# A change to a kernel

A Trainium2 kernel in Tile for eight cores. Each change is traced through the code before it is run; then its result is given, and at the end why.

## The inputs

From the reference program:

~~~python
kernel_name = 'mk_recurrent_d1_jaxref_r8_5b6736'
_drawn_inputs = setup_float32
def setup_float32(seed: int=0):
    np.random.seed(seed)
    _w = jnp.asarray
    def _L0_attn_setup():
        import jax, jax.numpy as jnp
        import numpy as np
        N_HEAD = 16
        PAGE_SIZE = 32
        ROPE_THETA = 10000.0
        def _rope_tables(T, D, dtype):
            inv = 1.0 / ROPE_THETA ** (np.arange(0, D, 2, dtype=np.float32) / D)
            ang = np.outer(np.arange(T, dtype=np.float32), inv)
            return (jnp.asarray(np.cos(ang), dtype), jnp.asarray(np.sin(ang), dtype))
        def _apply_rope(x, cos, sin):
            x1 = x[..., 0::2]
            x2 = x[..., 1::2]
            c = cos[None, :, None, :]
            s = sin[None, :, None, :]
            out = jnp.stack([x1 * c - x2 * s, x1 * s + x2 * c], axis=-1)
            return out.reshape(x.shape)
        key = jax.random.key(0)
        ks = jax.random.split(key, 6)
        B, T, E = (2, 256, 128)
        L = E // 2
        sc = lambda fan: 1.0 / np.sqrt(fan)
        return {'x': jax.random.normal(ks[0], (B, T, E), jnp.float32), 'wq': jax.random.normal(ks[1], (E, E), jnp.float32) * sc(E), 'w_down': jax.random.normal(ks[2], (E, L), jnp.float32) * sc(E), 'wk_up': jax.random.normal(ks[3], (L, E), jnp.float32) * sc(L), 'wv_up': jax.random.normal(ks[4], (L, E), jnp.float32) * sc(L), 'wo': jax.random.normal(ks[5], (E, E), jnp.float32) * sc(E)}
    _L0_attn_in = _L0_attn_setup()
    def _L0_ffn_setup():
        import jax, jax.numpy as jnp
        import numpy as np
        B, F, D, H, E, K = (4, 256, 128, 256, 8, 2)
        key = jax.random.key(0)
        ks = jax.random.split(key, 9)
        sc = lambda k, shape, fan_in: jax.random.normal(k, shape, jnp.float32) * fan_in ** (-0.5)
        return {'x': jax.random.normal(ks[0], (B, F, D), jnp.float32), 'rw1': sc(ks[1], (D, D), D), 'rb1': jnp.zeros((D,), jnp.float32), 'rw2': sc(ks[2], (D, E), D), 'rb2': jnp.zeros((E,), jnp.float32), 'ew1': sc(ks[3], (E, D, H), D), 'eb1': jnp.zeros((E, H), jnp.float32), 'ew2': sc(ks[4], (E, H, D), H), 'eb2': jnp.zeros((E, D), jnp.float32)}
    _L0_ffn_in = _L0_ffn_setup()
    _d = {'L0_attn_x': _L0_attn_in['x'], 'L0_attn_wq': _L0_attn_in['wq'], 'L0_attn_w_down': _L0_attn_in['w_down'], 'L0_attn_wk_up': _L0_attn_in['wk_up'], 'L0_attn_wv_up': _L0_attn_in['wv_up'], 'L0_attn_wo': _L0_attn_in['wo'], 'L0_ffn_rw1': _L0_ffn_in['rw1'], 'L0_ffn_rb1': _L0_ffn_in['rb1'], 'L0_ffn_rw2': _L0_ffn_in['rw2'], 'L0_ffn_rb2': _L0_ffn_in['rb2'], 'L0_ffn_ew1': _L0_ffn_in['ew1'], 'L0_ffn_eb1': _L0_ffn_in['eb1'], 'L0_ffn_ew2': _L0_ffn_in['ew2'], 'L0_ffn_eb2': _L0_ffn_in['eb2']}
    _x0 = _d['L0_attn_x']
    _d['L0_attn_x'] = jax.random.normal(jax.random.fold_in(jax.random.key(0), 1), (8, 512, 128), dtype=_x0.dtype)
    del _x0
    return _d
def setup_float32(seed=0):
    import zlib
    import numpy as np
    out = dict(_drawn_inputs(seed))
    spreads = {'L0_ffn_rb1': (0.0, 0.65),
     'L0_ffn_rb2': (0.0, 0.52),
     'L0_ffn_eb1': (0.0, 0.8),
     'L0_ffn_eb2': (0.0, 0.8)}
    factors = {}
    for name, (base, spread) in spreads.items():
        noise = np.random.default_rng([zlib.crc32(name.encode()), seed]).standard_normal(out[name].shape)
        drawn = base * np.exp(spread * noise) if base else spread * noise
        out[name] = jnp.asarray(drawn.astype(out[name].dtype))
    for name, factor in factors.items():
        out[name] = (out[name] * factor).astype(out[name].dtype)
    return out
def setup_inputs():
    return {k: jnp.asarray(v).astype(jnp.bfloat16) for k, v in setup_float32(0).items()}
~~~

## The kernel

This version passes the check below.

~~~python
from contextlib import ExitStack
import ml_dtypes
import numpy as np
from concourse import bass, masks, mybir
from concourse.replica_groups import get_dma_mask_from_physical, logical_to_physical_core_id
F32 = mybir.dt.float32
BF16 = mybir.dt.bfloat16
I32 = mybir.dt.int32
U32 = mybir.dt.uint32
ACT = mybir.ActivationFunctionType
ALU = mybir.AluOpType
AX = mybir.AxisListType
ENG = mybir.EngineType
T, E, H, D = 512, 128, 16, 8
L = 64
NE, HID = 8, 256
NT = T // 128
PAGE = 32
BIG = 1.0e30
EPS = 1e-5
SCALE = float(1.0 / np.sqrt(8.0))
SAFE = 75.0
FULL = [list(range(8))]
POOL_KZ = (8, 9, 10, 11, 12, 13, 14, 15)
def input_shard_spec():
    return {"L0_attn_x": (("core_a", "core_b", "hbm"), None, None)}
def _tables():
    bf = ml_dtypes.bfloat16
    inv = 1.0 / 10000.0 ** (np.arange(0, D, 2, dtype=np.float32) / D)
    ang = np.outer(np.arange(T, dtype=np.float32), inv)
    cos, sin = np.cos(ang), np.sin(ang)
    f = np.arange(128)
    pair = (f % D) // 2
    ropec = cos[:, pair].T
    ropes = sin[:, pair].T * np.where(f % 2 == 0, -1.0, 1.0)[:, None]
    rope = np.concatenate([ropec, ropes], axis=1)
    page = np.arange(T) // PAGE
    ext = np.zeros((128, 2, T), np.float32)
    hmask = np.zeros((128, H), np.float32)
    for half, base in ((0, 64), (1, 0)):
        ext[base:base + 8, 0] = 1.0
        for p in range(16):
            ext[base + 8 + p, 0] = page == p
            ext[base + 8 + p, 1] = np.where(page < p, -BIG, 0.0)
        for j in range(8):
            h = half * 8 + j
            hmask[h * 8:h * 8 + 8, h] = 1.0
            hmask[base + j, h] = 1.0
            hmask[base + 8:base + 24, h] = 1.0
    bo = np.zeros((128, H), np.float32)
    bo[f, f // D] = 1.0
    small = np.concatenate([hmask, bo, np.tile(np.arange(8, dtype=np.float32), (128, 1))], axis=1)
    return rope.astype(bf), ext.reshape(128, 2 * T).astype(bf), small.astype(np.float32)
def kernel(tc, ins, outs):
    nc = tc.nc
    out = outs[0]
    g = {k.replace("L0_attn_", "").replace("L0_ffn_", "f_"): v for k, v in ins.items()}
    rope_d, ext_d, small_d = [nc.inline_tensor(t, name=n) for t, n in zip(_tables(), ("c_rope", "c_ext", "c_small"))]
    V, S, P, G = nc.vector, nc.scalar, nc.gpsimd, nc.tensor
    with tc.sbuf_pool(name="cst", bufs=1) as cst, \
            tc.sbuf_pool(name="pp", bufs=4) as pp, \
            tc.sbuf_pool(name="wk", bufs=2) as wk, \
            tc.psum_pool(name="psA", bufs=1) as psA, \
            tc.psum_pool(name="psY", bufs=1) as psY, \
            tc.psum_pool(name="psV", bufs=2) as psV:
        def sb(shape, dt, name):
            return cst.tile(shape, dt, name=name)
        recv = [sb([64, 7, 2, 128], BF16, f"recv{i}") for i in range(NT)]
        with ExitStack() as late, tc.manual_schedule(engines={ENG.PE, ENG.Activation, ENG.DVE, ENG.Pool, ENG.SP}):
            x_sb = sb([128, NT, E], BF16, "x_sb")
            xs = g["x"][0].rearrange("(j p) e -> p j e", p=128)
            nc.sync.dma_start(out=x_sb[:, 0:2], in_=xs[:, 0:2])
            S.dma_start(out=x_sb[:, 2:4], in_=xs[:, 2:4])
            wd = sb([128, L], BF16, "wd")
            nc.sync.dma_start(out=wd[:], in_=g["w_down"][:, :])
            rw1 = sb([128, 128], BF16, "rw1")
            nc.sync.dma_start(out=rw1[:], in_=g["f_rw1"][:, :])
            ew1 = [sb([128, 2, HID], BF16, f"ew1_{i}") for i in range(4)]
            def ld_ew1(i, eng):
                eng.dma_start(out=ew1[i][:], in_=g["f_ew1"][2 * i:2 * i + 2].rearrange("e d h -> d e h"))
            ld_ew1(0, S)
            wkv = sb([64, 2, 128], BF16, "wkv")
            nc.sync.dma_start(out=wkv[:, 0], in_=g["wk_up"][:, :])
            rope = sb([128, 2, T], BF16, "rope")
            nc.sync.dma_start(out=rope[:], in_=rope_d[:, :].rearrange("p (c t) -> p c t", c=2))
            nc.sync.dma_start(out=wkv[:, 1], in_=g["wv_up"][:, :])
            wq = sb([128, 128], BF16, "wq")
            nc.sync.dma_start(out=wq[:], in_=g["wq"][:, :])
            for i in (1, 2, 3):
                ld_ew1(i, nc.sync)
            kq = sb([128, 4, T], BF16, "kq")
            kx = (kq[:, 0], kq[:, 2])
            qx = (kq[:, 1], kq[:, 3])
            fr = (slice(0, 64), slice(64, 128))
            extv = ext_d[:, :].rearrange("p (c t) -> p c t", c=2)
            nc.sync.dma_start(out=kq[64:128, 0:2], in_=extv[64:128])
            nc.sync.dma_start(out=kq[0:64, 2:4], in_=extv[0:64])
            ew2 = [sb([128, 4, 2, 128], BF16, f"ew2_{i}") for i in range(2)]
            for i in range(2):
                nc.sync.dma_start(out=ew2[i][:], in_=g["f_ew2"][4 * i:4 * i + 4].rearrange("e (c p) d -> p e c d", p=128))
            eb2 = sb([NE, 128], BF16, "eb2")
            nc.sync.dma_start(out=eb2[:], in_=g["f_eb2"][:, :])
            wo = sb([128, 128], BF16, "wo")
            nc.sync.dma_start(out=wo[:], in_=g["wo"][:, :])
            x_pm = sb([128, NT, E], BF16, "x_pm")
            for b in range(2):
                nc.sync.dma_start(out=x_pm[64 * b:64 * b + 64], in_=g["x"][0].rearrange("(j a b) e -> b a j e", a=64, b=2)[b])
            ident = sb([128, 128], BF16, "ident")
            masks.make_identity(nc, ident[:])
            bias_in = sb([17, 128], BF16, "bias_in")
            P.dma_start(out=bias_in[0:16], in_=g["f_eb1"][:, :].rearrange("e (c p) -> (e c) p", p=128))
            P.dma_start(out=bias_in[16:17], in_=g["f_rb1"][:].rearrange("(o p) -> o p", o=1))
            rw2 = sb([128, NE], BF16, "rw2")
            P.dma_start(out=rw2[:], in_=g["f_rw2"][:, :])
            rb2 = sb([128, NE], BF16, "rb2")
            P.dma_start(out=rb2[:], in_=g["f_rb2"][:].partition_broadcast(128))
            small = sb([128, 40], F32, "small")
            P.dma_start(out=small[:], in_=small_d[:, :])
            hmask = small[:, 0:16]
            bo = small[:, 16:32]
            iota8 = small[:, 32:40]
            wz = sb([128, T], BF16, "wz")
            epsb = sb([128, 1], F32, "epsb")
            scr = sb([128, 1], F32, "scr")
            V.memset(wz[:], 0.0)
            V.memset(epsb[:], EPS)
            for r in recv[0:2]:
                V.memset(r[:], 0.0)
            wt = psY.tile([128, T], F32, name="warm", tag="y")
            def filler(n=1, w=T):
                for _ in range(n):
                    G.matmul(wt[:, 0:w], wz[:, 0:128], wz[:, 0:w], start=True, stop=True)
            filler(5)
            xn = sb([128, NT, E], BF16, "xn")
            stats = sb([128, NT, 6], F32, "stats")
            mv = sb([128, NT, 2], F32, "mv")
            rstd = sb([128, NT], F32, "rstd")
            xnT = sb([128, T], BF16, "xnT")
            tps = [psV.tile([128, 2, 128], BF16, name="tp", tag="v") for _ in range(2)]
            def ln_stats(hf):
                for j in (2 * hf, 2 * hf + 1):
                    V.bn_stats(out=stats[:, j], in_=x_sb[:, j])
                for j in (2 * hf, 2 * hf + 1):
                    V.bn_aggr(out=mv[:, j], in_=stats[:, j])
                sl = slice(2 * hf, 2 * hf + 2)
                S.activation(rstd[:, sl], mv[:, sl, 1], ACT.Sqrt, bias=epsb[:])
            def ln_apply(hf):
                sl = slice(2 * hf, 2 * hf + 2)
                V.reciprocal(rstd[:, sl], rstd[:, sl])
                for j in (2 * hf, 2 * hf + 1):
                    V.tensor_scalar(xn[:, j], x_sb[:, j], mv[:, j, 0:1], rstd[:, j:j + 1], ALU.subtract, ALU.mult)
                for j in (2 * hf, 2 * hf + 1):
                    G.transpose(tps[hf][:, j - 2 * hf], xn[:, j], ident[:])
            with tc.psum_pool(name="psI", bufs=3) as psI:
                ln_stats(0)
                wdp = psI.tile([64, 128], BF16, name="wdp", tag="i")
                G.transpose(wdp[:], wd[:], ident[:])
                wdT = sb([64, 128], BF16, "wdT")
                S.copy(wdT[:], wdp[:])
                filler(2)
                ln_stats(1)
                wcp = psI.tile([128, 128], F32, name="wcp", tag="i")
                G.matmul(wcp[:], wdT[:], wkv[:, 0], start=True, stop=True)
                wkvc = sb([128, 2, 128], BF16, "wkvc")
                filler(1, 128)
                S.activation(scr[:], epsb[:], ACT.Silu)
                S.copy(wkvc[:, 0], wcp[:])
                ln_apply(0)
                filler(1, 256)
                ln_apply(1)
                filler(1, 256)
                btp = psI.tile([128, 17], BF16, name="btp", tag="i")
                G.transpose(btp[:], bias_in[:], ident[0:17, 0:17])
                for hf in range(2):
                    V.tensor_copy(xnT[:, 256 * hf:256 * hf + 256], tps[hf][:].rearrange("p a b -> p (a b)"))
                bT = sb([128, 17], F32, "bT")
                V.tensor_copy(bT[:], btp[:])
            wqs = sb([128, 64, 2], BF16, "wqs")
            wks = sb([128, 64, 2], BF16, "wks")
            def swap(dst, src):
                sv = src.rearrange("p (i two) -> p i two", two=2)
                P.tensor_copy(dst[:, :, 0], sv[:, :, 1])
                P.tensor_copy(dst[:, :, 1], sv[:, :, 0])
            rh = sb([128, T], BF16, "rh")
            hT = [sb([128, 2, T], BF16, f"hT{e}") for e in range(NE)]
            Pz = sb([128, 2, 8, 128], BF16, "Pz")
            xnTd = sb([128, 8, 2, 64], BF16, "xnTd")
            vrep = sb([128, 8, 8, 2, D + 1], BF16, "vrep")
            kz = sb([128, 8, 8, 2, 64], BF16, "kz")
            amax = sb([128, 2], F32, "amax")
            gate = sb([128, NT, NE], F32, "gate")
            gt2 = sb([128, NT, NE], F32, "gt2")
            gbf = sb([128, NT, NE], BF16, "gbf")
            gT = sb([NE, T], BF16, "gT")
            gB = sb([128, NE, T], BF16, "gB")
            gd = nc.dram_tensor("gates_rows", [NE, T], BF16)
            rt = {}
            def rot_mm(w, wt_, which):
                p = psV.tile([128, T], F32, name="p", tag="v")
                G.matmul(p[:], wt_, xnT[:], start=True, stop=True)
                t = wk.tile([128, T], BF16, name=f"t{which}")
                rt[w, which] = (p, t)
            def rot_mul(w, which):
                p, t = rt[w, which]
                V.tensor_mul(t[:], p[:], rope[:, which])
            def rot_max(w):
                V.tensor_reduce(amax[:, w:w + 1], rt[w, 0][0][:], AX.X, ALU.max, apply_absolute_value=True)
            def rot_add(w):
                (_, t1), (_, t2) = rt[w, 0], rt[w, 1]
                V.tensor_add(kq[fr[0], w], t1[fr[0]], t2[fr[0]])
            def rot_add_pool(w):
                (_, t1), (_, t2) = rt[w, 0], rt[w, 1]
                P.tensor_add(kq[fr[1], 2 + w], t1[fr[1]], t2[fr[1]])
            def kzmul(h):
                eng = P if h in POOL_KZ else V
                eng.tensor_scalar(kz[:, h // 2, :, h % 2], kx[h // 8].rearrange("p (c k) -> p c k", k=64), hmask[:, h:h + 1], None, ALU.mult)
            with tc.psum_pool(name="psF", bufs=4) as psF:
                rps = psV.tile([128, T], F32, name="rps", tag="v")
                G.matmul(rps[:], rw1[:], xnT[:], start=True, stop=True)
                def ffn1(e):
                    ps = [psF.tile([128, T], F32, name="ffps", tag="f") for _ in range(2)]
                    for c in range(2):
                        G.matmul(ps[c][:], ew1[e // 2][:, e % 2, 128 * c:128 * c + 128], xnT[:], start=True, stop=True)
                    for c in range(2):
                        S.activation(hT[e][:, c], ps[c][:], ACT.Silu, bias=bT[:, 2 * e + c:2 * e + c + 1])
                S.activation(rh[:], rps[:], ACT.Silu, bias=bT[:, 16:17])
                P.memset(vrep[:], 0.0)
                P.memset(vrep[0:64, :, :, 0, D:D + 1], 1.0)
                P.memset(vrep[64:128, :, :, 1, D:D + 1], 1.0)
                swap(wks, wkvc[:, 0])
                swap(wqs, wq[:])
                P.memset(Pz[:, :, :, 0:64], 0.0)
                for hh in range(2):
                    P.tensor_copy(xnTd[:, :, hh], xnT[:].rearrange("p (c k) -> p c k", k=64))
                rot_mm(0, wkvc[:, 0], 0)
                ffn1(0)
                rot_mm(0, wks[:].rearrange("p a b -> p (a b)"), 1)
                rot_mul(0, 0)
                lgp = psA.tile([128, NT, NE], F32, name="lgp", tag="a")
                for j in range(NT):
                    G.matmul(lgp[:, j], rh[:, 128 * j:128 * j + 128], rw2[:], start=True, stop=True)
                lg = sb([128, NT, NE], F32, "lg")
                V.tensor_tensor(lg[:], lgp[:], rb2[:].unsqueeze(1).to_broadcast([128, NT, NE]), ALU.add)
                ffn1(1)
                mx = sb([128, NT, 8], F32, "mx")
                mi = sb([128, NT, 8], U32, "mi")
                dd = sb([128, NT], F32, "dd")
                mif = sb([128, NT, 2], F32, "mif")
                w01 = sb([128, NT, 2], F32, "w01")
                for j in range(NT):
                    V.max(mx[:, j], lg[:, j])
                V.tensor_sub(dd[:], mx[:, :, 0], mx[:, :, 1])
                for j in range(NT):
                    V.max_index(mi[:, j], mx[:, j], lg[:, j])
                V.tensor_copy(mif[:], mi[:, :, 0:2])
                S.activation(dd[:], dd[:], ACT.Tanh, scale=0.5)
                P.tensor_scalar(w01[:, :, 0], dd[:], 0.5, 0.5, ALU.mult, ALU.add)
                P.tensor_scalar(w01[:, :, 1], dd[:], -0.5, 0.5, ALU.mult, ALU.add)
                rot_mul(0, 1)
                for k, dst in ((0, gate), (1, gt2)):
                    V.tensor_tensor(dst[:], iota8.unsqueeze(1).to_broadcast([128, NT, NE]), mif[:, :, k:k + 1].to_broadcast([128, NT, NE]), ALU.is_equal)
                for k, dst in ((0, gate), (1, gt2)):
                    P.tensor_mul(dst[:], dst[:], w01[:, :, k:k + 1].to_broadcast([128, NT, NE]))
                P.tensor_add(gbf[:], gate[:], gt2[:])
                rot_add_pool(0)
                for r in recv[2:4]:
                    P.memset(r[:], 0.0)
                rot_max(0)
                rot_add(0)
                wcp2 = psA.tile([128, 128], F32, name="wcp2", tag="a")
                G.matmul(wcp2[:], wdT[:], wkv[:, 1], start=True, stop=True)
                V.tensor_copy(wkvc[:, 1], wcp2[:])
                ffn1(2)
                filler()
                ffn1(3)
                rot_mm(1, wqs[:].rearrange("p a b -> p (a b)"), 1)
                ffn1(4)
                rot_mm(1, wq[:], 0)
                gtp = psA.tile([NE, NT, 128], BF16, name="gtp", tag="a")
                for j in range(NT):
                    G.transpose(gtp[:, j], gbf[:, j], ident[:])
                V.tensor_copy(gT[:], gtp[:].rearrange("e j t -> e (j t)"))
                yps = psY.tile([128, T], F32, name="yps", tag="y")
                G.matmul(yps[:], ident[:], xnT[:], start=True, stop=False)
                nc.sync.dma_start(out=gd[:, :], in_=gT[:])
                for e2 in range(4):
                    nc.sync.dma_start(out=gB[:, 2 * e2:2 * e2 + 2], in_=gd[2 * e2:2 * e2 + 2, :].partition_broadcast(128))
                rot_mul(1, 1)
                rot_mul(1, 0)
                rot_add_pool(1)
                rot_max(1)
                sq = sb([128, 2], F32, "sq")
                V.tensor_mul(sq[:], amax[:], amax[:])
                rot_add(1)
                G.matmul(yps[:], eb2[:], gT[:], start=False, stop=False)
                vr = [psV.tile([128, 4, 128], F32, name="vr", tag="v") for _ in range(2)]
                def vrep_mm(c4):
                    for c in range(4):
                        G.matmul(vr[c4][:, c], xnTd[:, 4 * c4 + c].rearrange("p a b -> p (a b)"), wkvc[:, 1], start=True, stop=True)
                def vrep_out(c4):
                    for hh in range(2):
                        rows = slice(64 * hh, 64 * hh + 64)
                        V.tensor_copy(vrep[rows, 4 * c4:4 * c4 + 4, :, hh, 0:D], vr[c4][rows].rearrange("p c (g two d) -> p c g two d", two=2, d=D)[:, :, :, hh])
                ffn1(5)
                ffn1(6)
                bps = psA.tile([1, 2, H], F32, name="bps", tag="a")
                for w in range(2):
                    G.matmul(bps[:, w], sq[:, w:w + 1], bo, start=True, stop=True)
                vrep_mm(0)
                vrep_mm(1)
                bsb = sb([1, 2, H], F32, "bsb")
                bpr = sb([1, H], F32, "bpr")
                bmx = sb([1, 1], F32, "bmx")
                flag = sb([1, 1], I32, "flag")
                kzmul(0)
                V.tensor_copy(bsb[:], bps[:])
                kzmul(1)
                V.tensor_mul(bpr[:], bsb[:, 0], bsb[:, 1])
                kzmul(2)
                V.tensor_reduce(bmx[:], bpr[:], AX.X, ALU.max)
                kzmul(3)
                V.tensor_scalar(flag[:], bmx[:], float((SAFE / SCALE) ** 2), None, ALU.is_le)
                for h in POOL_KZ:
                    kzmul(h)
                ffn1(7)
                for _ in range(2):
                    G.matmul(yps[:], wz[:, 0:128], wz[:], start=False, stop=False)
            def gating(e):
                V.tensor_mul(hT[e][:], hT[e][:], gB[:, e].unsqueeze(1).to_broadcast([128, 2, T]))
            def ffn2(e, cs=(0, 1)):
                for c in cs:
                    G.matmul(yps[:], ew2[e // 4][:, e % 4, c], hT[e][:, c], start=False, stop=(e == NE - 1 and c == 1))
            cc = late.enter_context(tc.collective(replica_groups=FULL, shared_outs=[r[:] for r in recv], sems=NT))
            with tc.psum_pool(name="psS", bufs=2) as psS:
                safe = nc.values_load(flag[:], min_val=0, max_val=1)
                with tc.If(safe < 1):
                    mt = sb([128, NT, 128], BF16, "mt")
                    V.memset(mt[:], 0.0)
                    for h2 in range(8):
                        half, base = h2 // 4, 64 * (1 - h2 // 4)
                        km = [wk.tile([128, T], BF16, name=f"km{u}") for u in range(2)]
                        for u in range(2):
                            V.tensor_scalar(km[u][:], kx[half], hmask[:, 2 * h2 + u:2 * h2 + u + 1], None, ALU.mult)
                        for j in range(NT):
                            ps = psS.tile([128, 2, T], F32, name="mxps", tag="s")
                            for u in range(2):
                                G.matmul(ps[:, u], qx[half][:, 128 * j:128 * j + 128], km[u][:], start=True, stop=True)
                            c0 = base + (2 * h2) % 8
                            V.tensor_reduce(mt[:, j, c0:c0 + 2], ps[:], AX.X, ALU.max, negate=True)
                    mtp = psA.tile([128, NT, 128], BF16, name="mtp", tag="a")
                    for j in range(NT):
                        G.transpose(mtp[:, j], mt[:, j], ident[:])
                    for i, base in ((0, 64), (1, 0)):
                        V.tensor_copy(qx[i][base:base + 8], mtp[base:base + 8].rearrange("p a b -> p (a b)"))
                wo2 = sb([128, 128], BF16, "wo2")
                P.tensor_scalar(wo2[:], wo[:], 0.5, None, ALU.mult)
                units = []
                blocks = [(qb, gi, c) for gi in range(8) for qb in (3, 2) for c in range(2 * qb + 1)]
                units += [("b", blocks[c0:c0 + 8]) for c0 in range(0, len(blocks), 8)]
                units += [("h", [(qb, gi, 2 * qb + 1) for qb in (3, 2) for gi in range(8)])]
                for qb in (1, 0):
                    blocks = [(qb, gi, c) for c in range(2 * qb + 1) for gi in range(8)]
                    units += [("b", blocks[c0:c0 + 8]) for c0 in range(0, len(blocks), 8)]
                    units += [("h", [(qb, gi, 2 * qb + 1) for gi in range(8)])]
                def scores(u):
                    kind, blocks = u
                    n, off = (128, 0) if kind == "b" else (64, 64)
                    sc = psS.tile([128, len(blocks), n], F32, name="sc", tag="s")
                    for i, (qb, gi, c) in enumerate(blocks):
                        G.matmul(sc[:, i], kz[:, gi, c].rearrange("p a b -> p (a b)"), qx[gi // 4][:, 128 * qb + off:128 * qb + 128], start=True, stop=True)
                    return sc
                pzi = [0]
                def softexp(u, sc):
                    kind, blocks = u
                    if kind == "b":
                        pt = pp.tile([128, 8, 128], BF16, name="P")
                        S.activation(pt[:], sc[:], ACT.Exp, scale=SCALE)
                        return [pt[:, i] for i in range(8)]
                    n = len(blocks) // 8
                    k = pzi[0] % 2
                    pzi[0] += n
                    dst = Pz[:, k:k + n].rearrange("p a g q -> p (a g) q")
                    S.activation(dst[:, :, 64:128], sc[:], ACT.Exp, scale=SCALE)
                    return [Pz[:, k + i // 8, i % 8] for i in range(len(blocks))]
                avs = {}
                def attend(u, pts):
                    done = []
                    for (qb, gi, c), pt in zip(u[1], pts):
                        if qb not in avs:
                            avs[qb] = psV.tile([128, H, D + 1], F32, name="av", tag="v")
                            G.matmul(avs[qb][:].rearrange("p h d -> p (h d)"), wz[:, 0:128], wz[:, 0:H * (D + 1)], start=True, stop=False)
                        last = c == 2 * qb + 1 and gi == 7
                        G.matmul(avs[qb][:, 2 * gi:2 * gi + 2].rearrange("p h d -> p (h d)"), pt, vrep[:, c, gi].rearrange("p h d -> p (h d)"), start=False, stop=last)
                        if last:
                            done.append(qb)
                    return done
                Gs = sb([128, NT, 128], BF16, "Gs")
                def tail_a(qb, av):
                    rec = wk.tile([128, H], F32, name="rec")
                    V.reciprocal(rec[:], av[:, :, D])
                    at = wk.tile([128, H, D], BF16, name="at")
                    V.tensor_tensor(at[:], av[:, :, 0:D], rec[:].unsqueeze(2).to_broadcast([128, H, D]), ALU.mult)
                    return at
                def tail_b(at):
                    atp = psA.tile([128, 128], BF16, name="atp", tag="a")
                    G.transpose(atp[:], at[:].rearrange("p h d -> p (h d)"), ident[:])
                    atT = wk.tile([128, 128], BF16, name="atT")
                    V.tensor_copy(atT[:].rearrange("p (b a) -> p a b", b=2), atp[:].rearrange("p (a b) -> p a b", b=2))
                    return atT
                ots = [sb([128, 128], BF16, f"ot{qb}") for qb in range(NT)]
                def tail_c(qb, atT):
                    sp = psY.tile([128, 128], F32, name="sp", tag="y")
                    G.matmul(sp[:], atT[:], wo2[:], start=True, stop=True)
                    ob = wk.tile([128, 128], F32, name="ob")
                    V.tensor_mul(ob[:], sp[:], Gs[:, qb])
                    V.tensor_add(ots[qb][:], ob[:], x_pm[:, qb])
                sched = {}
                def at_step(i, f):
                    sched.setdefault(i, []).append(f)
                box = {}
                def g_tanh():
                    th = sb([128, T], F32, "th")
                    S.activation(th[:], yps[:], ACT.Tanh, scale=0.5)
                    gt = sb([128, T], BF16, "gt")
                    def even_odd(t, b):
                        return t[:].rearrange("p (j a b) -> p b j a", j=NT, b=2)[:, b]
                    for b in range(2):
                        V.scalar_tensor_tensor(gt[:].rearrange("p (j b a) -> p b j a", j=NT, b=2)[:, b], even_odd(th, b), 1.0, even_odd(yps, b), ALU.add, ALU.mult)
                    box["gt"] = gt
                def g_back():
                    gps = psA.tile([128, NT, 128], BF16, name="gps", tag="a")
                    for j in range(NT):
                        G.transpose(gps[:, j], box["gt"][:, 128 * j:128 * j + 128], ident[:])
                    V.tensor_copy(Gs[:], gps[:])
                for c4 in range(2):
                    vrep_out(c4)
                for e in range(3):
                    gating(e)
                kzmul(4)
                kzmul(5)
                gating(3)
                kzmul(6)
                kzmul(7)
                for e in range(4, NE):
                    gating(e)
                tiles = {0: scores(units[0]), 1: scores(units[1])}
                ffn2(0)
                todo = [(e, c) for e in range(1, NE) for c in range(2)]
                where = [0, 1, 2, 3, 3, 4, 5, 5, 6, 7, 7, 8, 9, 9]
                for k, (e, c) in zip(where, todo):
                    at_step(k, lambda e=e, c=c: ffn2(e, (c,)))
                at_step(10, g_tanh)
                post = {12: [g_back]}
                n = len(units)
                def bstep(qb, at):
                    box[qb] = tail_b(at)
                plan = {3: ((13, 0), (14, 0)), 2: ((13, 1), (14, 1)), 1: ((17, 0), (17, 0))}
                for i, u in enumerate(units):
                    pts = softexp(u, tiles.pop(i))
                    if i + 2 < n:
                        tiles[i + 2] = scores(units[i + 2])
                    for f in sched.get(i, []):
                        f()
                    done = attend(u, pts)
                    for f in post.get(i, []):
                        f()
                    for qb in done:
                        at = tail_a(qb, avs[qb])
                        if i == n - 1:
                            bstep(qb, at)
                            tail_c(qb, box[qb])
                            continue
                        (bi, bp), (ci, cp) = plan[qb]
                        (post if bp else sched).setdefault(bi, []).append(lambda qb=qb, at=at: bstep(qb, at))
                        (post if cp else sched).setdefault(ci, []).append(lambda qb=qb: tail_c(qb, box[qb]))
            for arm in tc.SwitchCoreId([ENG.Pool], n=128):
                rank = arm.logical % 8
                base = arm.logical - rank
                root = logical_to_physical_core_id(base)
                if rank:
                    mask = get_dma_mask_from_physical(arm.pa.phys, root)
                    for qi, qb in enumerate((3, 2, 1, 0)):
                        for b in range(2):
                            cc.remote_dma(recv[qb][:, rank - 1, b], ots[qb][64 * b:64 * b + 64], remote_sem=cc.sems[qi], pid=root % 8, routing_id=arm.pa.rid, dma_engine_mask=mask)
                else:
                    total = 2 * sum(get_dma_mask_from_physical(logical_to_physical_core_id(base + r), root).bit_count() for r in range(1, 8))
                    cc.wait_entry_barrier(synchronizes=[r[:] for r in recv])
                    for qi, qb in enumerate((3, 2, 1, 0)):
                        cc.wait_inc(cc.sems[qi], total, acquire=[recv[qb][:]])
            for qb in (3, 2, 1, 0):
                rows = slice(128 * qb, 128 * qb + 128)
                for b in range(2):
                    S.dma_start(out=out[0, rows, :].rearrange("(a b) f -> b a f", b=2)[b], in_=ots[qb][64 * b:64 * b + 64])
                nc.sync.dma_start(out=out[1:8, rows, :].rearrange("r (a b) f -> a r (b f)", b=2), in_=recv[qb][:].rearrange("a r b f -> a r (b f)"))
~~~

## The check

Each version is built for the chip and then run in the instruction-level simulator with its race detector on. The run must end, and the outputs must be finite and agree with the reference within bounds. A version can fail by a data race, a semaphore race, a deadlock, NaN or inf, wrong values, a read of memory that it has not written, or a refusal by the build. The simulator fills memory that was never written with NaN and refuses most reads of bytes that still belong to an earlier tile. Tile gives a tile its slot at its first write; tiles of one tag take their slots in the order in which the code first writes them, while other ready work may be reordered; a deadlock over slots is found when the kernel is built. The race detector takes semaphore waits and drains, with what follows from them, as order. Queue order serves between TensorE's matmuls and transposes, except in the row-tile case below; on another engine it does not order a compute instruction's write after an earlier compute instruction's read, whatever the distance. It also counts as data races, when nothing orders them, two engines on one PSUM bank and 32-partition quadrant, reads included; two matmuls from different row tiles of one tiling mode into one bank and quadrant; and two Pool instructions in which different Q7 cores both read or both write the same 16 partitions, the cores being counted from each operand's start partition. A wait on an engine's compute instruction covers its earlier compute instructions. Most reads of SBUF or PSUM bytes last written under another tensor's name are refused, padding included.

## Change 1, to the kernel above

~~~diff
--- before.py
+++ after.py
@@ -65,7 +65,7 @@
             tc.psum_pool(name="psV", bufs=2) as psV:
         def sb(shape, dt, name):
             return cst.tile(shape, dt, name=name)
-        recv = [sb([64, 7, 2, 128], BF16, f"recv{i}") for i in range(NT)]
+        recv = [sb([64, 8, 2, 128], BF16, f"recv{i}") for i in range(NT)]
         with ExitStack() as late, tc.manual_schedule(engines={ENG.PE, ENG.Activation, ENG.DVE, ENG.Pool, ENG.SP}):
             x_sb = sb([128, NT, E], BF16, "x_sb")
             xs = g["x"][0].rearrange("(j p) e -> p j e", p=128)
@@ -124,8 +124,10 @@
             scr = sb([128, 1], F32, "scr")
             V.memset(wz[:], 0.0)
             V.memset(epsb[:], EPS)
-            for r in recv[0:2]:
-                V.memset(r[:], 0.0)
+            def clear(eng, t):
+                eng.memset(t[:].rearrange("a r b f -> a (r b f)").bitcast(F32), 0.0)
+            for i in range(3):
+                clear(V, recv[i])
             wt = psY.tile([128, T], F32, name="warm", tag="y")
             def filler(n=1, w=T):
                 for _ in range(n):
@@ -193,7 +195,6 @@
             gbf = sb([128, NT, NE], BF16, "gbf")
             gT = sb([NE, T], BF16, "gT")
             gB = sb([128, NE, T], BF16, "gB")
-            gd = nc.dram_tensor("gates_rows", [NE, T], BF16)
             rt = {}
             def rot_mm(w, wt_, which):
                 p = psV.tile([128, T], F32, name="p", tag="v")
@@ -232,6 +233,7 @@
                 P.memset(Pz[:, :, :, 0:64], 0.0)
                 for hh in range(2):
                     P.tensor_copy(xnTd[:, :, hh], xnT[:].rearrange("p (c k) -> p c k", k=64))
+                clear(P, recv[3])
                 rot_mm(0, wkvc[:, 0], 0)
                 ffn1(0)
                 rot_mm(0, wks[:].rearrange("p a b -> p (a b)"), 1)
@@ -263,28 +265,27 @@
                     P.tensor_mul(dst[:], dst[:], w01[:, :, k:k + 1].to_broadcast([128, NT, NE]))
                 P.tensor_add(gbf[:], gate[:], gt2[:])
                 rot_add_pool(0)
-                for r in recv[2:4]:
-                    P.memset(r[:], 0.0)
                 rot_max(0)
                 rot_add(0)
-                wcp2 = psA.tile([128, 128], F32, name="wcp2", tag="a")
-                G.matmul(wcp2[:], wdT[:], wkv[:, 1], start=True, stop=True)
-                V.tensor_copy(wkvc[:, 1], wcp2[:])
                 ffn1(2)
                 filler()
                 ffn1(3)
-                rot_mm(1, wqs[:].rearrange("p a b -> p (a b)"), 1)
-                ffn1(4)
-                rot_mm(1, wq[:], 0)
                 gtp = psA.tile([NE, NT, 128], BF16, name="gtp", tag="a")
                 for j in range(NT):
                     G.transpose(gtp[:, j], gbf[:, j], ident[:])
                 V.tensor_copy(gT[:], gtp[:].rearrange("e j t -> e (j t)"))
+                for e in range(NE):
+                    nc.sync.dma_start(out=gB[:, e], in_=gT[e:e + 1, :].unsqueeze(1).to_broadcast([1, 128, T]))
+                for h in range(3):
+                    kzmul(h)
+                rot_mm(1, wqs[:].rearrange("p a b -> p (a b)"), 1)
+                ffn1(4)
+                rot_mm(1, wq[:], 0)
+                wcp2 = psA.tile([128, 128], F32, name="wcp2", tag="a")
+                G.matmul(wcp2[:], wdT[:], wkv[:, 1], start=True, stop=True)
+                V.tensor_copy(wkvc[:, 1], wcp2[:])
                 yps = psY.tile([128, T], F32, name="yps", tag="y")
                 G.matmul(yps[:], ident[:], xnT[:], start=True, stop=False)
-                nc.sync.dma_start(out=gd[:, :], in_=gT[:])
-                for e2 in range(4):
-                    nc.sync.dma_start(out=gB[:, 2 * e2:2 * e2 + 2], in_=gd[2 * e2:2 * e2 + 2, :].partition_broadcast(128))
                 rot_mul(1, 1)
                 rot_mul(1, 0)
                 rot_add_pool(1)
@@ -301,6 +302,11 @@
                     for hh in range(2):
                         rows = slice(64 * hh, 64 * hh + 64)
                         V.tensor_copy(vrep[rows, 4 * c4:4 * c4 + 4, :, hh, 0:D], vr[c4][rows].rearrange("p c (g two d) -> p c g two d", two=2, d=D)[:, :, :, hh])
+                def gating(e):
+                    V.tensor_mul(hT[e][:], hT[e][:], gB[:, e].unsqueeze(1).to_broadcast([128, 2, T]))
+                def ffn2(e, cs=(0, 1)):
+                    for c in cs:
+                        G.matmul(yps[:], ew2[e // 4][:, e % 4, c], hT[e][:, c], start=False, stop=(e == NE - 1 and c == 1))
                 ffn1(5)
                 ffn1(6)
                 bps = psA.tile([1, 2, H], F32, name="bps", tag="a")
@@ -312,24 +318,17 @@
                 bpr = sb([1, H], F32, "bpr")
                 bmx = sb([1, 1], F32, "bmx")
                 flag = sb([1, 1], I32, "flag")
-                kzmul(0)
                 V.tensor_copy(bsb[:], bps[:])
-                kzmul(1)
                 V.tensor_mul(bpr[:], bsb[:, 0], bsb[:, 1])
-                kzmul(2)
                 V.tensor_reduce(bmx[:], bpr[:], AX.X, ALU.max)
                 kzmul(3)
                 V.tensor_scalar(flag[:], bmx[:], float((SAFE / SCALE) ** 2), None, ALU.is_le)
                 for h in POOL_KZ:
                     kzmul(h)
                 ffn1(7)
-                for _ in range(2):
-                    G.matmul(yps[:], wz[:, 0:128], wz[:], start=False, stop=False)
-            def gating(e):
-                V.tensor_mul(hT[e][:], hT[e][:], gB[:, e].unsqueeze(1).to_broadcast([128, 2, T]))
-            def ffn2(e, cs=(0, 1)):
-                for c in cs:
-                    G.matmul(yps[:], ew2[e // 4][:, e % 4, c], hT[e][:, c], start=False, stop=(e == NE - 1 and c == 1))
+                gating(0)
+                gating(1)
+                ffn2(0)
             cc = late.enter_context(tc.collective(replica_groups=FULL, shared_outs=[r[:] for r in recv], sems=NT))
             with tc.psum_pool(name="psS", bufs=2) as psS:
                 safe = nc.values_load(flag[:], min_val=0, max_val=1)
@@ -358,10 +357,9 @@
                 blocks = [(qb, gi, c) for gi in range(8) for qb in (3, 2) for c in range(2 * qb + 1)]
                 units += [("b", blocks[c0:c0 + 8]) for c0 in range(0, len(blocks), 8)]
                 units += [("h", [(qb, gi, 2 * qb + 1) for qb in (3, 2) for gi in range(8)])]
-                for qb in (1, 0):
-                    blocks = [(qb, gi, c) for c in range(2 * qb + 1) for gi in range(8)]
-                    units += [("b", blocks[c0:c0 + 8]) for c0 in range(0, len(blocks), 8)]
-                    units += [("h", [(qb, gi, 2 * qb + 1) for gi in range(8)])]
+                units += [("b", [(0, gi, 0) for gi in range(8)])]
+                units += [("h", [(qb, gi, 2 * qb + 1) for qb in (0, 1) for gi in range(8)])]
+                units += [("b", [(1, gi, c) for gi in range(8)]) for c in range(3)]
                 def scores(u):
                     kind, blocks = u
                     n, off = (128, 0) if kind == "b" else (64, 64)
@@ -389,7 +387,7 @@
                         if qb not in avs:
                             avs[qb] = psV.tile([128, H, D + 1], F32, name="av", tag="v")
                             G.matmul(avs[qb][:].rearrange("p h d -> p (h d)"), wz[:, 0:128], wz[:, 0:H * (D + 1)], start=True, stop=False)
-                        last = c == 2 * qb + 1 and gi == 7
+                        last = gi == 7 and c == (2 if qb == 1 else 2 * qb + 1)
                         G.matmul(avs[qb][:, 2 * gi:2 * gi + 2].rearrange("p h d -> p (h d)"), pt, vrep[:, c, gi].rearrange("p h d -> p (h d)"), start=False, stop=last)
                         if last:
                             done.append(qb)
@@ -434,8 +432,7 @@
                     V.tensor_copy(Gs[:], gps[:])
                 for c4 in range(2):
                     vrep_out(c4)
-                for e in range(3):
-                    gating(e)
+                gating(2)
                 kzmul(4)
                 kzmul(5)
                 gating(3)
@@ -443,18 +440,20 @@
                 kzmul(7)
                 for e in range(4, NE):
                     gating(e)
-                tiles = {0: scores(units[0]), 1: scores(units[1])}
-                ffn2(0)
-                todo = [(e, c) for e in range(1, NE) for c in range(2)]
-                where = [0, 1, 2, 3, 3, 4, 5, 5, 6, 7, 7, 8, 9, 9]
+                tiles = {0: scores(units[0])}
+                ffn2(1)
+                tiles[1] = scores(units[1])
+                ffn2(2)
+                todo = [(e, c) for e in range(3, NE) for c in range(2)]
+                where = [1, 2, 3, 4, 5, 6, 7, 8, 9, 10]
                 for k, (e, c) in zip(where, todo):
                     at_step(k, lambda e=e, c=c: ffn2(e, (c,)))
-                at_step(10, g_tanh)
+                at_step(11, g_tanh)
                 post = {12: [g_back]}
                 n = len(units)
                 def bstep(qb, at):
                     box[qb] = tail_b(at)
-                plan = {3: ((13, 0), (14, 0)), 2: ((13, 1), (14, 1)), 1: ((17, 0), (17, 0))}
+                plan = {3: ((13, 1), (14, 1)), 2: ((14, 1), (15, 1)), 0: ((15, 1), (16, 1))}
                 for i, u in enumerate(units):
                     pts = softexp(u, tiles.pop(i))
                     if i + 2 < n:
@@ -477,18 +476,15 @@
                 rank = arm.logical % 8
                 base = arm.logical - rank
                 root = logical_to_physical_core_id(base)
-                if rank:
-                    mask = get_dma_mask_from_physical(arm.pa.phys, root)
-                    for qi, qb in enumerate((3, 2, 1, 0)):
-                        for b in range(2):
-                            cc.remote_dma(recv[qb][:, rank - 1, b], ots[qb][64 * b:64 * b + 64], remote_sem=cc.sems[qi], pid=root % 8, routing_id=arm.pa.rid, dma_engine_mask=mask)
-                else:
-                    total = 2 * sum(get_dma_mask_from_physical(logical_to_physical_core_id(base + r), root).bit_count() for r in range(1, 8))
+                mask = get_dma_mask_from_physical(arm.pa.phys, root)
+                for qi, qb in enumerate((3, 2, 0, 1)):
+                    for b in range(2):
+                        cc.remote_dma(recv[qb][:, rank, b], ots[qb][64 * b:64 * b + 64], remote_sem=cc.sems[qi], pid=root % 8, routing_id=arm.pa.rid, dma_engine_mask=mask)
+                if not rank:
+                    total = 2 * sum(get_dma_mask_from_physical(logical_to_physical_core_id(base + r), root).bit_count() for r in range(8))
                     cc.wait_entry_barrier(synchronizes=[r[:] for r in recv])
-                    for qi, qb in enumerate((3, 2, 1, 0)):
+                    for qi, qb in enumerate((3, 2, 0, 1)):
                         cc.wait_inc(cc.sems[qi], total, acquire=[recv[qb][:]])
-            for qb in (3, 2, 1, 0):
-                rows = slice(128 * qb, 128 * qb + 128)
-                for b in range(2):
-                    S.dma_start(out=out[0, rows, :].rearrange("(a b) f -> b a f", b=2)[b], in_=ots[qb][64 * b:64 * b + 64])
-                nc.sync.dma_start(out=out[1:8, rows, :].rearrange("r (a b) f -> a r (b f)", b=2), in_=recv[qb][:].rearrange("a r b f -> a r (b f)"))
+            for qb in (3, 2, 0, 1):
+                rows = out[:, 128 * qb:128 * qb + 128, :]
+                nc.sync.dma_start(out=rows.rearrange("r (a b) f -> a r (b f)", b=2), in_=recv[qb][:].rearrange("a r b f -> a r (b f)"))
~~~

### Trace

1. The diff in order.
- `recv[i]` becomes [64,8,2,128], with 4 KiB per partition.
- `clear` memsets through an F32 view: V for recv[0..2], P for recv[3], in place of the old memsets.
- `gd` goes. `gB[:, e]` is filled by eight SP DMAs straight from `gT[e:e+1]`.
- `gtp` now precedes `rot_mm(1, ...)` and `wcp2` follows it (psA tag "a", psV tag "v").
- `kzmul(0..2)` move earlier.
- `gating(0)`, `gating(1)` and `ffn2(0)` move before the `If`, and two zero matmuls into `yps` go.
- `units`, `last`, `plan`, `where` and the `g_tanh` step change.
- Rank 0 sends to itself, slots are `rank`, and `total` sums over eight ranks.
- The output is one DMA per qb, from `recv` only.

2. Clears. A row is 8*2*128 = 2048 bf16 = 1024 F32, so `"a r b f -> a (r b f)"` followed by the bitcast is a whole number of words. Both engines may write SBUF. Is every byte of each `recv` written before the `shared_outs` are published? V writes 0, 1, 2 and P writes 3, all before `late.enter_context(tc.collective(...))`. On non-root cores the final DMA therefore reads zeros, not unwritten bytes. The new Pool memset touches only recv[3], disjoint from its neighbours `xnTd` and `wks`.

3. Gate rows. `V.tensor_copy(gT[:], ...)` writes all eight rows, then SP reads row e as [1,128,512] with a step of 0 in the middle. The Trainium skill's DMA page says a source may repeat, and that the partition comes from dim 0; dim 0 is one partition here, and the repeat moves no partition. The destination `gB[:, e]` is [128,512], each element named once, eight disjoint slices of 1 KiB. Element counts are 65536 on both sides. The ranks differ, [1,128,512] against [128,512]. Would the builder object to the unit dim? The printed lines do not show it; this stays an open build risk. The removed `gd` had no other reader.

4. psA tag "a", one slot: lgp, gtp, wcp2, bps, then mtp or gps, then the atp tiles. Does the new order close a cycle? PE waits at gtp for `gbf`; Pool produces it from `w01`, `gate` and `gt2`, which depend on V and Activation work already issued. lgp was read by V in `lg`. V copies gtp to gT, does kzmul 0..2, then waits for wcp2. PE reaches wcp2 after `rot_mm(1,...,1)`, `ffn1(4)` and `rot_mm(1,...,0)`. Those two p tiles need the slots of p(0,0) and p(0,1), whose V readers `rot_mul(0,0)`, `rot_mul(0,1)` and `rot_max(0)` are all ahead of the gT copy. `ffn1(4)` needs only Activation's release. There is no cycle.

5. `kzmul(0..2)` reads `kx[0] = kq[:,0]`: rows 0-63 from `rot_add(0)`, issued before on V, and rows 64-127 from the ext DMA. `hmask` comes from `small`. All have writers earlier in the code. kzmul 3 follows the bound product, and 4..7 come later, so `kz` for gi 0..7 is complete before unit 11 needs gi 7.

6. `ffn2(0)` inside psF: `gating(0)` needs `hT[0]` (Activation) and `gB[:,0]` (DMA). `yps` was opened by `ident` x xnT with start=True, followed by the eb2 matmul, then this one. The warm tile shares psY, and its last use, `filler()` before `ffn1(3)`, precedes yps. The removed zero matmuls added nothing. PE order after the If: scores(0), ffn2(1), scores(1), ffn2(2). The V work these need (vrep_out, gating 2, kzmul) needs only vr matmuls issued earlier. No circular wait arises.

7. Unit list. The first group has 8*(7+5) = 96 blocks, units 0..11. Unit 12 is h for qb 3 and 2 (16 blocks). Unit 13 is b of qb 0. Unit 14 is h of qb 0 and 1 (16 blocks of 64 columns = 4 KiB, two banks). Units 15..17 are qb 1 with c = 0,1,2, and n = 18. Coverage for qb 1: c 3 in unit 14 and 0,1,2 after; for qb 0: c 0 and 1. Nothing is lost or doubled. Pz: unit 12 uses k=0..1 and pzi becomes 2; unit 14 uses k = 2%2 = 0, slice 0:2, in range, with unit 12's matmul readers tracked.

8. `last`. Is any group read early? qb 3: c 7; qb 2: c 5; both at gi 7, unit 12. qb 0: c 1, unit 14. qb 1: c 2, unit 17; its c 3 at unit 14 gives false. Each is the final block issued for its qb, and each group starts with a full zero matmul over 144 columns. psV: vr0 and vr1 are drained by vrep_out, av3 and av2 start in unit 0, av0 starts in unit 13 after tail_a(3), and av1 in unit 14 after tail_a(2). Two slots suffice.

9. Tail plan. todo holds 10 pairs, e 3..7, and `where` has 10 steps, 1..10; ffn2(7, c=1) with stop comes at 10 and g_tanh at 11, g_back at post 12. bstep 3 at post 13; tail_c 3 and bstep 2 at post 14; tail_c 2 and bstep 0 at post 15; tail_c 0 at post 16; qb 1 at the end. `at` (two buffers): at0 is first written after bstep 3. `atT`: atT0 at post 15 reuses atT3, read by tail_c 3 at post 14. sp takes yps's slot after g_tanh has read it. plan[1] is never looked up, since i = 17 takes the other branch. All four `ots` are written.

10. Exchange. Both sides index sems over (3,2,0,1). Each sender adds its mask's bit count twice per qb; `total` sums the same function over eight ranks, rank 0 included, where `arm.pa.phys` is root itself. The counts agree if the helper accepts equal ends. Slots `rank` 0..7 fit the eight-wide recv. Senders formerly called only `remote_dma`, so whatever readiness wait they need cannot depend on an explicit call in their arm. Rank 0 now calls it before `wait_entry_barrier`. Could the self-send wait for a signal given only by that later barrier call? The printed lines do not show where the ready signal is issued; the Trainium skill does not say. This remains a possible hang, not a demonstrated one.

11. Output: `rows` rearranged is [64,8,256], as is recv; b and f match the split of `ots` rows 64*b. The DMA follows `wait_inc(..., acquire=[recv[qb][:]])`, which covers the self-send too, so out[0] is filled from slot 0.

12. No printed line yields a wrong sum, an uncovered read or a slot cycle. The riskiest new access is rank 0's self-send into recv slot 0, closed for the reader by the eight-rank `total` and the acquire. What remains is unseen builder behaviour: the unit dim of step 3, the equal-core mask and the barrier order of step 10. The forecast is a pass, with a refusal or a hang as the alternatives.

Verdict before the run: it passes the check (chance of passing: 71 in 100).

### Result

The version passed the check.

## Why change 1 passed

A near version read memory that it had not written, or went out of bounds:

~~~text
concourse.bass_interp.WorkerFailure: Worker process crashed during simulation: 6 (exit code 1)
Worker 6 raised RuntimeError: Attempt to read data for sbuf tensor recv3_115 (id: 9) accessed memory that's uninitialized
~~~

From that version to this one:

~~~diff
--- before.py
+++ after.py
@@ -125,4 +125,8 @@
             V.memset(wz[:], 0.0)
             V.memset(epsb[:], EPS)
+            def clear(eng, t):
+                eng.memset(t[:].rearrange("a r b f -> a (r b f)").bitcast(F32), 0.0)
+            for i in range(3):
+                clear(V, recv[i])
             wt = psY.tile([128, T], F32, name="warm", tag="y")
             def filler(n=1, w=T):
@@ -230,4 +234,5 @@
                 for hh in range(2):
                     P.tensor_copy(xnTd[:, :, hh], xnT[:].rearrange("p (c k) -> p c k", k=64))
+                clear(P, recv[3])
                 rot_mm(0, wkvc[:, 0], 0)
                 ffn1(0)
~~~

The result rests on clearing `recv` on cores that receive nothing. All senders aim at `pid=root % 8`, so only the root gets remote writes. Yet the final loop `for qb in (3, 2, 0, 1):` stands outside the `SwitchCoreId` arms, so every core runs `nc.sync.dma_start(...)` with `in_=recv[qb]`. On the seven other cores the only writers of those bytes are the clears.

They cover everything: `for i in range(3): clear(V, recv[i])` and `clear(P, recv[3])`. A row is 8*2*128 = 2048 BF16, or 1024 F32 words, and all 64 partitions are written.

The near version lacks exactly these lines and stopped on worker 6: "Attempt to read data for sbuf tensor recv3_115 ... accessed memory that's uninitialized". `recv[3]` is the first buffer the output loop reads. The message names no instruction; the reader is likely that DMA. The rule, that such a read of unwritten SBUF bytes is refused, comes from the check and the message.

On the root, `cc.wait_entry_barrier(synchronizes=[r[:] for r in recv])` names the cleared buffers, and `acquire=[recv[qb][:]]` makes the output DMA wait for `total`, summed over `range(8)`, so slot 0 is included. No run without those two lines is shown (not run).

On a chip. No chip run of this version is shown, and a pass in the simulator leaves that open.

The trace in hindsight. Step 2 decided it: "On non-root cores the final DMA therefore reads zeros, not unwritten bytes" is the fact the near run confirms. Step 12 instead ranks rank 0's self-send as "The riskiest new access"; the near run failed for lack of the clears.

Step 5 is false in "before unit 11 needs gi 7". Each gi has 7+5 = 12 blocks, so gi 7 begins at block 84, and unit 10 (blocks 80 to 87) needs it first. The conclusion stands, since all `kzmul` calls precede `scores(units[10])`. Step 6 is too narrow in "needs only vr matmuls issued earlier": `gating(2)` also needs `hT[2]`, from `ffn1(2)`, and `gB[:, 2]`, from the `gT` DMA. Both are issued earlier as well, so no circular wait arises.

The open doubts of steps 3 and 10 rested on builder behaviour not printed. The result settles them for the build and simulator: the unit-dim DMA, the mask with equal ends and the self-send before the barrier call are accepted.

To carry over. When receive buffers fill on one core only but every core runs the output DMA from them, check that each core still writes every byte of each resized buffer before that DMA.
